# Relational graph convolution layer with batch norm, ReLU and row normalisation

A Trainium2 kernel in raw Bass, and a series of changes to it. Each change is traced through the code, then its result is given.

Edges are taken in chunks of 128, 16 chunks to a group and two groups to a pair. For each chunk GpSimd gathers source rows for an 18-slot ring, the vector engine builds a weighted one-hot over seven node slots times 65 relations, and the tensor engine multiplies the two into one of six PSUM banks. The first six slots are evacuated into `agg`, and `add_carry` adds the seventh to the first node column of the next chunk. `transform` multiplies a pair by the relation weights into `tb[p % 2]`, and `add_group` adds each half into `H`, which starts from the root product. Counting semaphores order the engines, and a flag selects a general path for inputs that do not fit the windows.

## The inputs

The reference program's inputs, by name, type and shape:

~~~text
x: float32 [6250, 128]
src: int32 [200000]
dst: int32 [200000]
edge_type_65: int32 [200000]
L0_gnn_W_rel: float32 [65, 128, 128]
L0_gnn_W_root: float32 [128, 128]
L0_gnn_bias: float32 [128]
L0_gnn_W_res: float32 [128, 128]
L0_gnn_b_res: float32 [128]
L0_gnn_gamma: float32 [128]
L0_gnn_beta: float32 [128]
~~~

## The kernel

This version passes the check below. Parts that the changes do not touch are left out, as marked.

~~~python
from contextlib import ExitStack
import concourse.bass as bass
from concourse import mybir
import numpy as np
F32 = mybir.dt.float32
F32R = mybir.dt.float32r
BF16 = mybir.dt.bfloat16
F16 = mybir.dt.float16
I32 = mybir.dt.int32
ALU = mybir.AluOpType
ACT = mybir.ActivationFunctionType
AX = mybir.AxisListType
ENG = mybir.EngineType
P = 128
GC = 16
TC = 128
SLOTS = 6
WIN = 72
HALO = 64
SB = 16
RING = 18
NOH = 10
NPS = 6
HI_AHEAD = 12
LO_AHEAD = 4
UP = 6
CMAX = 12
TFIRST = 4
CARRY_LAG = 11
CREG = 8
PE_CMP = 70
DVE_READ = 36
DVE_SEG = 40
DVE_CMP = 76
DVE_SUM = 94
DVE_W = 96
WARM = 20
DROWS = 3
PE_ROWS = 108
DVE_COLS = 114
PE_OFFS = 116
DVE_OFFS = 122
SCALE = 27720.0
EPS = 1e-5
CLAMPED = "the offsets are clamped to the aggregation region when they are made"
def ceil_div(a, b):
    return -(-a // b)
def gnn(nc, x, src, dst, et, w_rel, w_root, bias, w_res, b_res, gamma, beta, out):
    N, F = x.shape
    E = src.shape[0]
    R = w_rel.shape[0]
    assert F == P and w_rel.shape[1] == P and w_rel.shape[2] == P
    NCH = ceil_div(E, P)
    ELAST = E - (NCH - 1) * P
    G = ceil_div(NCH, GC)
    NPAIR = G // 2
    NTL = ceil_div(NCH, TC)
    NR = NCH - (NTL - 1) * TC
    GT = TC // GC
    GLAST = ceil_div(NR, GC)
    assert G % 2 == 0 and NTL >= 2 and NPAIR >= 3 and 0 < ELAST < P
    W6 = SLOTS * R
    OW = (SLOTS + 1) * R + 1
    GN = WIN + SLOTS
    PREG = 2 * GN * R
    XT = N // P
    NREM = N - XT * P
    assert XT % 4 == 0 and 0 < NREM
    XPIECE = XT // 4
    NROOT = XT // 4 + 1
    IW = OW // 3
    assert OW == 3 * IW
    HB = 2 * IW
    NBLK = ceil_div(N, HB)
    HW = 2 * HALO + P
    EW = HALO + P
    GK = 2048
    NGK = E // GK
    GREM = E - NGK * GK
    assert ELAST == HALO and HALO % SB == 0
    NT = ceil_div(N, P)
    NLAST = N - (NT - 1) * P
    BG = 7
    assert BG - DROWS == 4
    NB = NT // BG
    assert NB * BG == NT and NB > 3
    BNC = 250
    assert N % BNC == 0
    EARLY = N // BNC - 1
    LAST_G = 2 * (NPAIR - 1)
    xtab = nc.dram_tensor("xtab", (N, 2 * F), F32, kind="Internal").ap()
    hinit = nc.dram_tensor("hinit", (P, N), F32, kind="Internal").ap()
    def last_of_group(c):
        return c % GC == GC - 1 or c == NCH - 1
    def carries(n):
        return n - ceil_div(n, GC)
    def pair_len(p):
        return min(2 * GC, NCH - p * 2 * GC)
    def row_loads(t):
        return 8 + 5 * t if t < NTL - 1 else 8 + 5 * (NTL - 2) + 7
    with ExitStack() as ctx:
        def sb(name, shape, dt):
            return ctx.enter_context(nc.sbuf_tensor(name, shape, dt))
        def pb(name, shape, dt):
            return ctx.enter_context(nc.psum_tensor(name, shape, dt))
        def sem(name):
            return ctx.enter_context(nc.semaphore(name))
        wsb = sb("wsb", [P, R * F], F32)
        agg = sb("agg", [P, 2 * PREG], F32)
        H = sb("H", [P, N + WIN], F32)
# ... lines 111 to 135 left out
        NFL = 2 * NTL + NTL * GT
# ... lines 137 to 155 left out
        NS = 3
# ... lines 157 to 161 left out
        XST = (XT + 1) * 2 * F
# ... lines 163 to 171 left out
        WLO = R - RING
# ... lines 173 to 197 left out
        NCMP = 2 * HALO // SB
        NXT = len(xTs)
        assert 2 * NXT == NPS and UP <= NROOT and UP * 4 <= 2 * XPIECE and XPIECE == 4 * NXT and NCMP == 8
        assert UP == NPS and 4 * (NROOT - UP) + 3 <= 2 * GC
        CNT_PAIR = PE_CMP // (2 * GC)
        TURN_PAIR = PE_ROWS // (2 * GC)
# ... lines 204 to 207 left out
        assert PE_CMP + 2 * NCMP <= DVE_SUM and DVE_OFFS // (2 * GC) == TURN_PAIR and PE_ROWS % (2 * GC) > 10
        def pair_of_count(t):
            return (t - 1) * TC // (2 * GC) + CNT_PAIR
        def pair_of_turn(t):
            return (t - 1) * TC // (2 * GC) + TURN_PAIR
        rows_in = sem("rows_in")
# ... lines 214 to 234 left out
        turn_ps = sem("turn_ps")
        colsT_rdy = sem("colsT_rdy")
        offc_rdy = sem("offc_rdy")
        off_ps = sem("off_ps")
        offs_rdy = sem("offs_rdy")
        oh_rdy = sem("oh_rdy")
        gath = [sem(f"gath{s}") for s in range(RING)]
        agg_ps = sem("agg_ps")
        evac = sem("evac")
        carried = sem("carried")
        root_tr = sem("root_tr")
        root_xT = sem("root_xT")
        root_ps = sem("root_ps")
        root_h = sem("root_h")
        wsum_rdy = sem("wsum_rdy")
        up_h = sem("up_h")
        hinit_out = sem("hinit_out")
        trans_ps = sem("trans_ps")
        h_add = sem("h_add")
# ... lines 254 to 290 left out
        def root_x(b):
            return xTs[b % NXT if b < UP else b % 2]
        def root_bank(b):
            return (ps[b % NXT], ps[NXT + b % NXT]) if b < UP else (tb[0], tb[1])
        def root_nodes(b):
            if b < NROOT - 1:
                o = H[:, 0:XT * P].rearrange("o (p t) -> o t p", t=XT)[:, 4 * b:4 * b + 4, :]
                return o, root_bank(b)[1][:].rearrange("o (t p) -> o t p", p=P)
            return H[:, XT * P:N], root_bank(b)[1][:, 0:NREM]
        def rows_ps(b, t):
            return last_banks[2 * (b % NS) + t // 4][:, t % 4 * P:(t % 4 + 1) * P]
        def col(c, n=1):
            return cols[:, c:c + n]
        def tc(c):
            return tcol[:, c:c + 1]
        def colvec(a):
            return a.rearrange("(p a) -> p a", a=1)
        def registers(ap, engine, hi):
            return nc.values_load_multi_w_load_instructions(
                ap, engines=[engine], min_val=0, max_val=hi, skip_runtime_bounds_check_because=CLAMPED)[1]
        def both_paths(eng, fast, general):
            eng.wait_ge(flag_rdy, 1)
            bad = eng.value_load(flag[0:1, 0:1], min_val=0, max_val=P)
            with eng.If(bad == 0):
                fast()
            with eng.Else():
                general()
        def each_chunk(eng, one_chunk):
            with eng.Fori(0, NCH - 1) as i:
                one_chunk(i, P)
            one_chunk(NCH - 1, ELAST)
        GMM = ceil_div(R, 4)
        def rows_in_sbuf(c):
            return xg[c % RING]
        def agg_group(g):
            base, n = (g // 2 % 2) * PREG, (g % 2) * GN
            return agg[:, base:base + PREG].rearrange("f (r n) -> f r n", r=R)[:, :, n:n + GN]
        @block.sync
        def _(sp):
            def load_rows(t):
                a, n = t * TC * P, TC * P
                def rows(vec, lo, hi):
                    return vec[lo:hi].rearrange("(c e) -> c e", e=P)
                if t == 0:
                    sp.dma_start(dend[:], dst[E - 1:E].rearrange("(a e) -> a e", a=1).to_broadcast([P, 1])).then_inc(rows_in, 16)
                if t < NTL - 1:
                    sp.dma_start(srcr[:], rows(src, a, a + n)).then_inc(rows_in, 16)
                    for tile, vec in ((dsth, dst), (eth, et)):
                        if t == 0:
                            sp.dma_start(tile[0:1, HALO:P], vec[0:HALO].rearrange("(a e) -> a e", a=1)).then_inc(rows_in, 16)
                            sp.dma_start(tile[1:TC, 0:P], rows(vec, HALO, n - HALO)).then_inc(rows_in, 16)
                        else:
                            sp.dma_start(tile[:, 0:P], rows(vec, a - HALO, a - HALO + n)).then_inc(rows_in, 16)
                        sp.dma_start(tile[:, P:HW], rows(vec, a + HALO, a + HALO + n)).then_inc(rows_in, 16)
                    return
                m = NR - 1
                b = a + m * P
                sp.dma_start(srcr[0:m, :], rows(src, a, b)).then_inc(rows_in, 16)
                sp.dma_start(srcr[m:m + 1, 0:ELAST], src[b:E].rearrange("(a e) -> a e", a=1)).then_inc(rows_in, 16)
                for tile, vec in ((dsth, dst), (eth, et)):
                    sp.dma_start(tile[0:NR, 0:P], rows(vec, a - HALO, E)).then_inc(rows_in, 16)
                    sp.dma_start(tile[0:m, P:HW], rows(vec, a + HALO, E)).then_inc(rows_in, 16)
                sp.dma_start(dsth[m:m + 1, P:HW], dpad[0:1, :]).then_inc(rows_in, 16)
            sp.wait_ge(cleared, 3)
# ... lines 355 to 365 left out
            for q in range(5):
                sp.wait_ge(lo_rdy, q + 1)
                sp.wait_ge(hi_rdy, q + 1)
                if q < 4:
                    lo, hi = q * XPIECE, (q + 1) * XPIECE
                    sp.dma_start(xtab[0:XT * P, :].rearrange("(p t) f -> p t f", t=XT)[:, lo:hi, :],
                                 pieces[:, lo:hi, :]).then_inc(tab_out if q < 3 else tab_rest, 16)
                else:
                    sp.dma_start(xtab[XT * P:N, :], pieces[0:NREM, XT, :]).then_inc(tab_rest, 16)
# ... lines 375 to 377 left out
            load_rows(1)
            sp.wait_ge(first_lo, RING)
            sp.dma_start(wsb[:, WLO * F:R * F].rearrange("p (r f) -> p r f", f=F),
                         w_rel[WLO:R].rearrange("r p f -> p r f")).then_inc(w_in, 16)
            sp.wait_ge(up_h, UP)
            sp.wait_ge(root_h, NROOT - UP)
            sp.dma_start(hinit, H[:, 0:N]).then_inc(hinit_out, 16)
            for t in range(2, NTL):
                sp.wait_ge(raw_free, t)
                load_rows(t)
            def fast():
                pass
            def general():
                sp.wait_ge(hinit_out, 16)
                sp.wait_ge(h_add, 2 * (NPAIR - 2))
                sp.dma_start(H[:, 0:N], hinit).then_inc(g_hin, 16)
                def one_chunk(i, n):
                    sp.wait_ge(g_turn, i + 1)
                    sp.sem_inc(sp_turn)
                    for k, a in enumerate((src, dst, et)):
                        sp.dma_start(gint[0:n, k:k + 1],
                                     a[bass.ds(i * P, n)].rearrange("(p a) -> p a", a=1)).then_inc(g_in, 16)
                    def block(j, m, lo):
                        sp.wait_ge(g_used, i * (NGK + 1) + j + 1)
                        sp.sem_inc(sp_turn)
                        for tile, vec in ((gdst, dst), (get, et)):
                            sp.dma_start(tile[:, 0:m], vec[lo].rearrange("(a e) -> a e", a=1).to_broadcast([P, m])
                                         ).then_inc(g_blk, 16)
                    with sp.Fori(0, NGK) as j:
                        block(j, GK, bass.ds(j * GK, GK))
                    block(NGK, GREM, slice(NGK * GK, E))
                each_chunk(sp, one_chunk)
            sp.wait_ge(trans_ps, NPAIR - 1)
            sp.dma_start(xin[:, 0:NT - 1, :],
                         x[0:(NT - 1) * P, :].rearrange("(t p) f -> p t f", p=P)).then_inc(xr_in, 16)
            sp.dma_start(xin[0:NLAST, NT - 1, :], x[(NT - 1) * P:N, :]).then_inc(xr_in, 16)
            both_paths(sp, fast, general)
            def rows(a, b, n):
                return a[b * BG * P:b * BG * P + n * P, :].rearrange("(t p) f -> p t f", p=P)
            for b in range(NB):
# ... lines 418 to 420 left out
                if b < NB - 1:
                    sp.dma_start(rows(out, b, BG), oo[s]).then_inc(o_out[s], 16)
                else:
                    sp.dma_start(rows(out, b, BG - 1), oo[s][:, 0:BG - 1, :]).then_inc(o_out[s], 16)
                    sp.dma_start(out[(NT - 1) * P:N, :], oo[s][0:NLAST, BG - 1, :]).then_inc(o_out[s], 16)
            sp.wait_ge(o_out[(NB - 1) % 2], 16 * ((NB + 1) // 2 + 1))
            sp.wait_ge(o_out[NB % 2], 16 * (NB // 2))
        @block.gpsimd
        def _(pool):
# ... lines 430 to 433 left out
            nc.gpsimd.memset(ones[:], 1.0).then_inc(consts, 1)
            pool.wait_ge(consts, 1)
            nc.gpsimd.affine_select(out=ident[:], in_=ones[:], compare_op=ALU.is_equal, fill=0.0, base=0,
                                    pattern=[[-1, P]], channel_multiplier=1).then_inc(consts, 1)
# ... lines 438 to 442 left out
            for s in range(2):
                nc.gpsimd.affine_select(out=sell[s][:], in_=ones[:, 0:GT], compare_op=ALU.is_equal, fill=0.0,
                                        base=1 - GC, pattern=[[-GC, GT]], channel_multiplier=1).then_inc(consts, 1)
            pool.wait_ge(consts, 6)
            nc.gpsimd.affine_select(out=sell[1][:, GLAST - 1:GLAST], in_=ones[:, 0:1], compare_op=ALU.is_equal,
                                    fill=0.0, base=1 - NR, pattern=[[0, 1]], channel_multiplier=1).then_inc(consts, 1)
            nc.gpsimd.memset(H[:, N:N + WIN], 0.0).then_inc(consts, 1)
            nc.gpsimd.iota(iota3[:], [[IW, 3], [1, IW + 1]], base=0, channel_multiplier=0,
                           allow_small_or_imprecise_dtypes=True).then_inc(consts, 1)
            nc.gpsimd.memset(rest, 0.0).then_inc(consts, 1)
            nc.gpsimd.memset(head, 0.0).then_inc(consts, 1)
            pool.wait_ge(src_rdy, 1)
            for c in range(RING):
                pool.indirect_dma_start(
                    out=first_x[:, c, :], out_offset=None, in_=x,
                    in_offset=bass.IndirectOffsetOnAxis(ap=srcT[0][:, c:c + 1], axis=0)).then_inc(gath[c], 16)
            pool.wait_ge(tab_out, 16 * 3)
            pool.wait_ge(tab_rest, 16 * 2)
            for c in range(RING, NCH):
                t, k = c // TC, c % TC
                if k == 0:
                    pool.wait_ge(colsT_rdy, t + 1)
                pool.wait_ge(agg_ps, c - RING + 1)
                pool.indirect_dma_start(
                    out=xg[c % RING][:], out_offset=None, in_=xtab.bitcast(F32R),
                    in_offset=bass.IndirectOffsetOnAxis(ap=srcT[t % 2][:, k:k + 1], axis=0)).then_inc(gath[c % RING], 16)
            def fast():
                pass
            def general():
                def one_chunk(i, n):
                    pool.wait_ge(g_in, 48 * (i + 1))
                    pool.sem_inc(pool_turn)
                    pool.indirect_dma_start(
                        out=gx[:], out_offset=None, in_=x,
                        in_offset=bass.IndirectOffsetOnAxis(ap=gint[:, 0:1], axis=0)).then_inc(g_x, 16)
                each_chunk(pool, one_chunk)
            both_paths(pool, fast, general)
        @block.tensor
        def _(pe):
            def sum_matches(t, j):
                q, h = j // 2, j % 2
                pe.wait_ge(cmp_rdy, t * NCMP + j + 1)
                if j == 0 and t == 0:
                    pe.wait_ge(identb_rdy, 1)
                if j == 0 and t >= 1:
                    pe.wait_ge(h_add, 2 * (pair_of_count(t) - 1))
                for g in range(h * SB // 8, (h + 1) * SB // 8):
                    for back in range(2):
                        step = EW - 1 if back else EW
                        at = HALO - 1 - q * SB if back else HALO
                        full = same[:]
                        rows = bass.AP(tensor=full.tensor, offset=full.offset + at + 4 * g * step,
                                       ap=[list(full.ap[0]), [step, 4], [1, P]])
                        ins = nc.tensor.matmul(tally[:].rearrange("p (k e) -> p k e", e=P), identb[:], rows,
                                               start=(j == 0 and g == 0 and back == 0),
                                               stop=(j == NCMP - 1 and g == SB // 4 - 1 and back == 1))
                ins.then_inc(cmp_used, 1)
            def turn_rows(t):
                pe.wait_ge(rows_rdy, t + 1)
                if t >= 1:
                    pe.wait_ge(offs_rdy, t)
                    pe.wait_ge(h_add, 2 * (pair_of_turn(t) - 1))
                nc.tensor.transpose(turn[:, 0:P], vrow[:], ident[:])
                nc.tensor.transpose(turn[:, P:2 * P], segr[:], ident[:])
                if t >= 1:
                    nc.tensor.transpose(turn[:, 2 * P:3 * P], srcf[:], ident[:])
                nc.tensor.matmul(turn[:, 3 * P:3 * P + 1], sel[:], tc(T_B), start=True, stop=True).then_inc(turn_ps, 1)
            def turn_offsets(t):
                pe.wait_ge(offc_rdy, t + 1)
                nc.tensor.matmul(turn[0:1, 0:P], tc(T_OFF2), ident[:], start=True, stop=True)
                nc.tensor.matmul(turn[0:1, P:P + GT], tc(T_B), self_[:], start=True, stop=True)
                nc.tensor.matmul(turn[:, 2 * P:2 * P + GT], lastm[:], sell[t == NTL - 1][:], start=True,
                                 stop=True).then_inc(off_ps, 1)
            def root_transpose(b):
# ... lines 517 to 521 left out
                if b == UP:
                    pe.wait_ge(offs_rdy, 1)
                    for q in range(2, 5):
                        pe.wait_ge(x_in[q], 16)
# ... lines 526 to 529 left out
                for k in range(n):
                    ins = nc.tensor.transpose(root_bank(b)[0][:, k * P:(k + 1) * P], xnat[:, 4 * b + k, :], ident[:])
                ins.then_inc(root_tr, 1)
            def root_product(b):
                n = 4 if b < NROOT - 1 else 1
# ... lines 535 to 538 left out
                if b > UP:
                    pe.wait_ge(root_h, b - UP)
                pe.wait_ge(root_xT, b + 1)
                nc.tensor.matmul(root_bank(b)[1][:, 0:n * P], wsum[:], root_x(b)[:, 0:n * P], start=True,
                                 stop=True).then_inc(root_ps, 1)
            def aggregate(c):
# ... lines 545 to 547 left out
                else:
                    pe.wait_ge(gath[c % RING], 16 * (c // RING + 1))
                pe.wait_ge(oh_rdy, c + 1)
                if c < NXT:
                    pe.wait_ge(root_xT, UP - NXT + c + 1)
                elif c < NPS:
                    pe.wait_ge(up_h, UP - NPS + c + 1)
                else:
                    pe.wait_ge(evac, c - NPS + 1)
                    pe.wait_ge(carried, carries(c - NPS + 2))
                for part in range(2):
                    rows = rows_in_sbuf(c)[:, part * F:(part + 1) * F]
                    ins = nc.tensor.matmul(ps[c % NPS][:, 0:OW], rows, onehot[o][:], start=(part == 0), stop=(part == 1))
                ins.then_inc(agg_ps, 1)
            def pair_rhs(p, r):
                a = (p % 2) * PREG
                return agg[:, a:a + PREG].rearrange("f (r g n) -> f r g n", r=R, g=2)[:, r, :, 0:WIN]
            def transform(p, lo, hi):
                if lo == 0:
                    pe.wait_ge(evac, min((p + 1) * 2 * GC, NCH))
                    pe.wait_ge(carried, carries(min((p + 1) * 2 * GC, NCH)))
                    if p == 0:
                        pe.wait_ge(w_in, 32)
                    if p == 1:
                        pe.wait_ge(root_h, NROOT - UP)
                    if p >= 2:
                        pe.wait_ge(h_add, 2 * (p - 1))
                    for t in range(1, NTL):
                        if p == pair_of_turn(t):
                            pe.wait_ge(offs_rdy, t + 1)
                        if p == pair_of_count(t):
                            pe.wait_ge(count_rdy, t + 1)
                o = tb[p % 2][:, 0:2 * WIN].rearrange("o (g n) -> o g n", g=2)
                for r in range(lo, hi):
                    ins = nc.tensor.matmul(o, wsb[:, r * F:(r + 1) * F], pair_rhs(p, r), start=(r == 0), stop=(r == R - 1))
                if hi == R:
                    ins.then_inc(trans_ps, 1)
            pe.wait_ge(consts, 7)
            pe.wait_ge(srcf_rdy, 1)
            nc.tensor.transpose(turn[:, 2 * P:3 * P], srcf[:], ident[:]).then_inc(src_ps, 1)
            sum_matches(0, 0)
            sum_matches(0, 1)
# ... lines 590 to 629 left out
            pe.wait_ge(bad_rdy, 1)
            pe.wait_ge(h_add, 2 * (NPAIR - 2))
            nc.tensor.matmul(tb[(NPAIR - 1) % 2][0:1, 0:1], col(BAD), ones[:, 0:1], start=True, stop=True).then_inc(bad_ps, 1)
            def fast():
                transform(NPAIR - 1, 0, R)
            def general():
                def one_chunk(i, n):
                    pe.wait_ge(g_x, 16 * (i + 1))
                    nc.tensor.transpose(tb[0][:, 0:P], gx[:], ident[:]).then_inc(g_tr, 1)
                    pe.wait_ge(g_xT, i + 1)
                    for q in range(GMM):
                        hi = min(512, R * F - 512 * q)
                        if q >= 1:
                            pe.wait_ge(g_st, i * GMM + q)
                        nc.tensor.matmul(ps[q % 4][:, 0:hi], gxT[:], wsb[:, 512 * q:512 * q + hi], start=True,
                                         stop=True).then_inc(g_mm, 1)
                    for b in range(NBLK):
                        pe.wait_ge(g_oh, i * NBLK + b + 1)
                        nc.tensor.matmul(tb[1][:, 0:HB], gmsg[:], goh[:, 0:HB], start=True,
                                         stop=True).then_inc(g_hp, 1)
                each_chunk(pe, one_chunk)
# ... lines 651 to 678 left out
            def root_copy(b):
                n = 4 if b < NROOT - 1 else 1
                act.wait_ge(root_tr, b + 1)
                if NXT <= b < UP:
                    act.wait_ge(root_ps, b - NXT + 1)
                if b >= UP:
                    act.wait_ge(root_ps, b - 1)
                nc.scalar.activation(root_x(b)[:, 0:n * P], root_bank(b)[0][:, 0:n * P], ACT.Copy).then_inc(root_xT, 1)
            def root_up(b):
                act.wait_ge(root_ps, b + 1)
                o, i = root_nodes(b)
                nc.scalar.activation(o, i, ACT.Identity, bias=col(BSUM), scale=1.0).then_inc(up_h, 1)
            def split(q):
                lo, hi = (q * XPIECE, (q + 1) * XPIECE) if q < 4 else (XT, XT + 1)
                act.wait_ge(x_in[q], 16)
                nc.scalar.activation(stage[:, lo:hi, 0:F], xnat[:, lo:hi, :], ACT.Copy).then_inc(hi_rdy, 1)
            def first_rows(c):
                act.wait_ge(gath[c], 16)
                nc.scalar.activation(xg[c][:, 0:F], first_x[:, c, :], ACT.Copy).then_inc(first_hi, 1)
# ... lines 698 to 738 left out
            def fast():
                pass
            def general():
                def one_chunk(i, n):
                    act.wait_ge(g_tr, i + 1)
                    nc.scalar.activation(gxT[:], tb[0][:, 0:P], ACT.Copy).then_inc(g_xT, 1)
                each_chunk(act, one_chunk)
# ... lines 746 to 749 left out
            def relu(b):
                h = H[:, b * BG * P:(b + 1) * BG * P]
                nc.scalar.activation(h, h, ACT.Relu, bias=col(SHF), scale=col(SCL)).then_inc(relu_rdy, 1)
            def root_of(b):
                act.wait_ge(lv_rdy, b + 1)
                nc.scalar.activation(lrs[:, b % NS, 1, :], lrs[:, b % NS, 0, :], ACT.Sqrt).then_inc(lstd_rdy, 1)
            def scale_rows(b):
                act.wait_ge(lnorm_rdy, b + 1)
                if b >= 2:
                    act.wait_ge(o_out[b % 2], 16 * (b // 2))
                for t in range(BG - DROWS):
                    n = NLAST if b * BG + t == NT - 1 else P
                    ins = nc.scalar.activation(oo[b % 2][0:n, t, :], rows_ps(b, t)[0:n, :], ACT.Identity,
                                               bias=lrs[0:n, b % NS, 3, t:t + 1], scale=lrs[0:n, b % NS, 2, t:t + 1])
                ins.then_inc(o_rdy, 1)
# ... lines 765 to 774 left out
        def _(dve):
            steps = [0]
            def step(ins):
                ins.then_inc(dstep, 1)
                steps[0] += 1
                return steps[0]
            def split(q):
                lo, hi = (q * XPIECE, (q + 1) * XPIECE) if q < 4 else (XT, XT + 1)
                dve.wait_ge(hi_rdy, q + 1)
                nc.vector.scalar_tensor_tensor(out=stage[:, lo:hi, F:2 * F], in0=xnat[:, lo:hi, :], scalar=1.0,
                                               in1=stage[:, lo:hi, 0:F], op0=ALU.mult,
                                               op1=ALU.subtract).then_inc(lo_rdy, 1)
            def first_rest(c):
                dve.wait_ge(first_hi, c + 1)
                nc.vector.scalar_tensor_tensor(out=xg[c][:, F:2 * F], in0=first_x[:, c, :], scalar=1.0,
                                               in1=xg[c][:, 0:F], op0=ALU.mult, op1=ALU.subtract).then_inc(first_lo, 1)
# ... lines 791 to 808 left out
            def segments_of(t, wide_at, prod_at, rise_at):
# ... lines 810 to 818 left out
                nc.vector.scalar_tensor_tensor(out=move[:], in0=eth[:, HALO:EW], scalar=float(W6), in1=segr[:],
                                               op0=ALU.add, op1=ALU.subtract).then_inc(raw_free, 1)
                dve.wait_ge(dstep, rise_at)
                nc.vector.tensor_scalar(flags[:, 2 * t + 1:2 * t + 2], tc(T_RISE), float(SLOTS), None, ALU.is_gt)
# ... lines 823 to 827 left out
            def shifted(s, n, w):
                full = rel[:]
                return bass.AP(tensor=full.tensor, offset=full.offset + s, ap=[list(full.ap[0]), [1, n], [1, w]])
            def compare(t, j):
                h, n = j % 2, SB // 2
                lo = HALO - (j + 1) * n
                o = same[:, h * n * EW:(h + 1) * n * EW].rearrange("p (k e) -> p k e", e=EW)[:, :, lo:EW]
                here = rel[:, lo:EW].rearrange("p (a e) -> p a e", a=1).to_broadcast([P, n, EW - lo])
                if t * NCMP + j >= 2:
                    dve.wait_ge(cmp_used, t * NCMP + j - 1)
                nc.vector.scalar_tensor_tensor(out=o, in0=here, scalar=1.0, in1=shifted(lo + j * n + 1, n, EW - lo),
                                               op0=ALU.mult, op1=ALU.is_equal).then_inc(cmp_rdy, 1)
            def count(t):
                dve.wait_ge(cmp_used, (t + 1) * NCMP)
                nc.vector.tensor_reduce(ncnt[:], tally[:].rearrange("p (k e) -> p e k", e=P), AX.X,
                                        ALU.add).then_inc(count_rdy, 1)
            def weights(t, low_at):
                dve.wait_ge(count_rdy, t + 1)
# ... lines 846 to 856 left out
            def columns_of(t):
                s = t % 2
                dve.wait_ge(turn_ps, t + 1)
                if t >= 2:
                    dve.wait_ge(agg_ps, TC * (t - 1))
                nc.vector.tensor_copy(vT[s][:], turn[:, 0:P])
                ins = nc.vector.tensor_copy(segT[s][:], turn[:, P:2 * P])
                if t >= 1:
                    ins = nc.vector.tensor_copy(srcT[s][:], turn[:, 2 * P:3 * P])
                ins.then_inc(colsT_rdy, 1)
                at = step(nc.vector.tensor_copy(tc(T_BG), turn[:, 3 * P:3 * P + 1]))
                dve.wait_ge(dstep, at)
# ... lines 869 to 871 left out
                nc.vector.tensor_scalar(tc(T_OFF2), tc(T_OFF), 0.0, float(WIN - 1), ALU.max, ALU.min)
                nc.vector.tensor_scalar(lastm[:], ones[:], tc(T_LASTG), None, ALU.mult).then_inc(offc_rdy, 1)
            def offsets_of(t):
                s, lo, hi = t % 2, t * GT, (t + 1) * GT
                dve.wait_ge(off_ps, t + 1)
                if t >= 2:
                    dve.wait_ge(evac, TC * (t - 1))
                nc.vector.tensor_copy(offrow[s][:], turn[0:1, 0:P])
                nc.vector.tensor_copy(brow[0:1, lo:hi], turn[0:1, P:P + GT])
# ... lines 881 to 883 left out
                    nc.vector.tensor_scalar(flags[0:1, NFL:NFL + 1], turn[0:1, at:at + 1], float(EARLY * BNC), None,
                                            ALU.is_lt)
                nc.vector.tensor_scalar(flags[:, 2 * NTL + lo:2 * NTL + hi], turn[:, 2 * P:2 * P + GT], float(WIN - 1),
                                        None, ALU.is_gt).then_inc(offs_rdy, 1)
            def one_hot(c):
                t, k, o = c // TC, c % TC, c % NOH
                if k == 0:
                    dve.wait_ge(colsT_rdy, t + 1)
                if c >= NOH:
                    dve.wait_ge(agg_ps, c - NOH + 1)
                nc.vector.tensor_scalar(onehot[o][:].rearrange("p (a b) -> p a b", a=3), iota3[:, :, 0:IW], segT[t % 2][:, k:k + 1], vT[t % 2][:, k:k + 1],
                                        ALU.is_equal, ALU.mult).then_inc(oh_rdy, 1)
            offs = [()]
            def add_carry(c):
                t, k = c // TC, c % TC
                if k % CREG == 0:
                    dve.wait_ge(offs_rdy, t + 1)
                    offs[0] = registers(offrow[t % 2][0:1, k:k + CREG], ENG.DVE, WIN - 1)
                if c % GC == 0:
                    return
                dve.wait_ge(evac, c + 1)
                first = agg_group(c // GC)[:, :, bass.ds(offs[0][k % CREG], 1)]
                over = ps[(c - 1) % NPS][:, W6:W6 + R].rearrange("f (r n) -> f r n", n=1)
                nc.vector.scalar_tensor_tensor(out=first, in0=over, scalar=1.0, in1=first, op0=ALU.mult,
                                               op1=ALU.add).then_inc(carried, 1)
            def root_add(b):
                dve.wait_ge(root_ps, b + 1)
                o, i = root_nodes(b)
                nc.vector.tensor_scalar(o, i, col(BSUM), None, ALU.add).then_inc(root_h, 1)
            def add_group(g):
                p, s = g // 2, g % 2
                dve.wait_ge(trans_ps, p + 1)
                if g == 0:
                    dve.wait_ge(up_h, UP)
                    dve.wait_ge(root_h, NROOT - UP)
                    dve.wait_ge(hinit_out, 16)
                else:
                    dve.wait_ge(h_add, g)
                base = registers(brow[0:1, g:g + 1], ENG.DVE, N - 1)[0]
                nc.vector.scalar_tensor_tensor(out=tmph[:, s, :], in0=iota3[:, 0, 0:WIN], scalar=lastg[:, g:g + 1],
                                               in1=tb[p % 2][:, s * WIN:(s + 1) * WIN], op0=ALU.is_le,
                                               op1=ALU.mult).then_inc(h_tmp, 1)
                dve.wait_ge(h_tmp, g + 1)
                h = H[:, bass.ds(base, WIN)]
                nc.vector.scalar_tensor_tensor(out=h, in0=tmph[:, s, :], scalar=1.0 / SCALE, in1=h, op0=ALU.mult,
                                               op1=ALU.add).then_inc(h_add, 1)
            nc.vector.memset(flags[:, NFL:NFL + 1], 0.0)
            dve.wait_ge(consts, 7)
# ... lines 932 to 941 left out
            for q in range(HALO // SB):
# ... lines 943 to 945 left out
                if q == 1:
                    dve.wait_ge(small_in, 64)
                    dve.wait_ge(wroot_in, 32)
                    bsum_at = step(nc.vector.tensor_tensor(col(BSUM), col(B_BIAS), col(B_RES), ALU.add))
                    nc.vector.tensor_tensor(wsum[:], wroot[:], wres[:], ALU.add).then_inc(wsum_rdy, 1)
            split(4)
            count(0)
            weights(0, low_at)
            columns_of(0)
            for c in range(LO_AHEAD):
                first_rest(c)
            offsets_of(0)
            dve.wait_ge(consts, 9)
            dve.wait_ge(dstep, bsum_at)
            for c in range(NCH):
                p, i, t, k = c // (2 * GC), c % (2 * GC), c // TC, c % TC
                one_hot(c)
                if c >= CARRY_LAG:
                    add_carry(c - CARRY_LAG)
                if c + LO_AHEAD < RING:
                    first_rest(c + LO_AHEAD)
                if 10 <= c < 10 + 4 * (NROOT - UP) and c % 4 == 2:
                    root_add(UP + (c - 10) // 4)
                if p >= 2 and i in (6, 10):
                    add_group(2 * (p - 2) + (i == 10))
                if t + 1 < NTL:
                    if k == DVE_READ:
                        wide_at, prod_at, rise_at = rows_of(t + 1)
                    if k == DVE_SEG:
                        low_at, seg_at = segments_of(t + 1, wide_at, prod_at, rise_at)
                    if DVE_CMP <= k < DVE_CMP + 2 * NCMP and k % 2 == 0:
                        compare(t + 1, (k - DVE_CMP) // 2)
# ... lines 978 to 981 left out
                    if k == DVE_COLS:
                        columns_of(t + 1)
                    if k == DVE_OFFS:
                        offsets_of(t + 1)
                if c == NCH - GC:
                    dve.wait_ge(offs_rdy, NTL)
                    at = step(nc.vector.tensor_reduce(tcol[:, 10:11], flags[:], AX.X, ALU.max))
                    dve.wait_ge(dstep, at)
                    nc.vector.tensor_scalar(col(BAD), tcol[:, 10:11], 0.0, None, ALU.is_gt).then_inc(bad_rdy, 1)
            for c in range(NCH - CARRY_LAG, NCH):
                add_carry(c)
            dve.wait_ge(bad_ps, 1)
            nc.vector.tensor_copy(flag[:], tb[(NPAIR - 1) % 2][0:1, 0:1]).then_inc(flag_rdy, 1)
            def block_stats(lo, hi):
                for c in range(lo, hi):
                    nc.vector.bn_stats(bst[:, c, :], H[:, c * BNC:(c + 1) * BNC]).then_inc(bn_step, 1)
            def fast():
                for g in range(2 * (NPAIR - 2), LAST_G):
                    add_group(g)
                dve.wait_ge(h_add, LAST_G)
                block_stats(0, EARLY)
                for g in range(LAST_G, G):
                    add_group(g)
                dve.wait_ge(h_add, G)
                block_stats(EARLY, N // BNC)
            def general():
                NST = 8
                dve.wait_ge(agg_ps, NCH)
                dve.wait_ge(evac, NCH)
                dve.wait_ge(carried, carries(NCH))
                dve.wait_ge(g_hin, 16)
                nc.vector.tensor_scalar(gblk, iota3[:, 0, 0:NBLK], -float(HB), None, ALU.mult).then_inc(g_used, 1)
                def reset():
                    nc.vector.memset(gint[:, 0:1], 0)
                    nc.vector.memset(gint[:, 1:2], -1000)
                    nc.vector.memset(gint[:, 2:3], 1000).then_inc(g_turn, 1)
                reset()
                def one_chunk(i, n):
                    st = i * NST
                    dve.wait_ge(g_in, 48 * (i + 1))
                    nc.vector.tensor_copy(gcol[:, 0:1], gint[:, 2:3]).then_inc(g_step, 1)
                    nc.vector.tensor_copy(gcol[:, 1:2], gint[:, 1:2]).then_inc(g_step, 1)
                    nc.vector.scalar_tensor_tensor(out=gkey, in0=gint[:, 1:2], scalar=float(R), in1=gint[:, 2:3],
                                                   op0=ALU.mult, op1=ALU.add).then_inc(g_step, 1)
                    dve.wait_ge(g_step, st + 3)
                    nc.vector.tensor_scalar(gdl, gblk, gcol[:, 1:2], None, ALU.add).then_inc(g_step, 1)
                    for j in range(NGK + 1):
                        m = GK if j < NGK else GREM
                        dve.wait_ge(g_blk, 32 * (i * (NGK + 1) + j + 1))
                        nc.vector.scalar_tensor_tensor(out=gkeys[:, 0:m], in0=gdst[:, 0:m], scalar=float(R),
                                                       in1=get[:, 0:m], op0=ALU.mult, op1=ALU.add).then_inc(g_key, 1)
                        dve.wait_ge(g_key, i * (NGK + 1) + j + 1)
                        nc.vector.tensor_scalar(gjunk[:, 0:m], gkeys[:, 0:m], gkey, 0.0, ALU.is_equal, ALU.add,
                                                accum_out=gcnt[:, j:j + 1]).then_inc(g_used, 1)
                        dve.wait_ge(g_used, i * (NGK + 1) + j + 2)
                    nc.vector.tensor_reduce(gcol[:, 2:3], gcnt, AX.X, ALU.add).then_inc(g_step, 1)
                    dve.wait_ge(g_step, st + 5)
                    nc.vector.tensor_scalar(gcol[:, 5:6], gcol[:, 2:3], 1.0, None, ALU.max).then_inc(g_step, 1)
                    dve.wait_ge(g_step, st + 6)
                    nc.vector.reciprocal(gcol[:, 3:4], gcol[:, 5:6]).then_inc(g_step, 1)
                    dve.wait_ge(g_step, st + 7)
                    nc.vector.tensor_scalar(grel, iota3[:, 0, 0:R], gcol[:, 0:1], gcol[:, 3:4], ALU.is_equal,
                                            ALU.mult).then_inc(g_step, 1)
                    dve.wait_ge(g_step, st + 8)
                    dve.wait_ge(g_step, st + 6)
                    adds = R - GMM
                    r = a = 0
                    for q in range(GMM):
                        dve.wait_ge(g_mm, i * GMM + q + 1)
                        m = min(4, R - 4 * q)
                        for k in range(m):
                            part = ps[q % 4][:, k * F:(k + 1) * F]
                            if r == 0:
                                ins = nc.vector.tensor_scalar(gmsg[:], part, grel[:, 0:1], None, ALU.mult)
                            else:
                                if k == 0:
                                    dve.wait_ge(g_st, i * GMM + q)
                                else:
                                    dve.wait_ge(g_msg, i * adds + a)
                                ins = nc.vector.scalar_tensor_tensor(out=gmsg[:], in0=part, scalar=grel[:, r:r + 1],
                                                                     in1=gmsg[:], op0=ALU.mult, op1=ALU.add)
                            r += 1
                            if k == m - 1:
                                ins.then_inc(g_st, 1)
                            else:
                                ins.then_inc(g_msg, 1)
                                a += 1
                    dve.wait_ge(g_st, (i + 1) * GMM)
                    for b in range(NBLK):
                        w = min(HB, N - HB * b)
                        nc.vector.tensor_scalar(goh[:, 0:HB].rearrange("p (a b) -> p a b", a=2), iota3[:, 0:2, 0:IW], gdl[:, b:b + 1], None,
                                                ALU.is_equal).then_inc(g_oh, 1)
                        dve.wait_ge(g_hp, i * NBLK + b + 1)
                        h = H[:, HB * b:HB * b + w]
                        nc.vector.tensor_tensor(h, h, tb[1][:, 0:w], ALU.add).then_inc(g_h, 1)
                    dve.wait_ge(g_h, (i + 1) * NBLK)
                    reset()
# ... lines 1079 to 1096 left out
            def row_scales(b):
                s = b % NS
                dve.wait_ge(lstd_rdy, b + 1)
                nc.vector.reciprocal(lrs[:, s, 2, :], lrs[:, s, 1, :]).then_inc(row_step, 1)
                step[0] += 1
                dve.wait_ge(row_step, step[0])
                nc.vector.scalar_tensor_tensor(out=lrs[:, s, 3, :], in0=lmv[:, s, :, 0], scalar=-1.0,
                                               in1=lrs[:, s, 2, :], op0=ALU.mult, op1=ALU.mult).then_inc(lnorm_rdy, 1)
# ... lines 1105 to 1136 left out
            def fast_and_tail():
                fast()
                tail()
            def general_and_tail():
                general()
                block_stats(0, N // BNC)
                tail()
            both_paths(dve, fast_and_tail, general_and_tail)
_INS = ['x', 'src', 'dst', 'edge_type_65', 'L0_gnn_W_rel', 'L0_gnn_W_root', 'L0_gnn_bias', 'L0_gnn_W_res',
        'L0_gnn_b_res', 'L0_gnn_gamma', 'L0_gnn_beta']
def kernel(**inputs):
# ... lines 1148 to 1153 left out
    for name in _INS:
        a = _np.ascontiguousarray(inputs[name])
        arrays[f"in_{name}_dram"] = a
        args.append(nc.dram_tensor(f"in_{name}_dram", a.shape, _mybir.dt.from_np(a.dtype), kind="ExternalInput").ap())
    args.append(nc.dram_tensor("out_0_dram", inputs["x"].shape, _mybir.dt.float32, kind="ExternalOutput").ap())
# ... lines 1159 to 1162 left out
~~~

## The check

Each version is built for the chip and then run in the instruction-level simulator with its race detector on. The run must end, and the outputs must be finite and agree with the reference within bounds. A version can fail by a data race (a PSUM bank conflict among them), a semaphore race, a deadlock, NaN or inf, wrong values, a read of memory that it has not written, or a refusal by the build. The simulator fills memory that was never written with NaN and refuses most reads of bytes that still belong to an earlier tile.

## Change 1, to the kernel above

~~~diff
--- before.py
+++ after.py
@@ -554,7 +554,8 @@
                     pe.wait_ge(up_h, UP - NPS + c + 1)
                 else:
                     pe.wait_ge(evac, c - NPS + 1)
-                    pe.wait_ge(carried, carries(c - NPS + 2))
+                    if c - NPS >= 1:
+                        pe.wait_ge(carried, carries(c - NPS + 2))
                 for part in range(2):
                     rows = rows_in_sbuf(c)[:, part * F:(part + 1) * F]
                     ins = nc.tensor.matmul(ps[c % NPS][:, 0:OW], rows, onehot[o][:], start=(part == 0), stop=(part == 1))
@@ -964,8 +965,8 @@
                     add_carry(c - CARRY_LAG)
                 if c + LO_AHEAD < RING:
                     first_rest(c + LO_AHEAD)
-                if 10 <= c < 10 + 4 * (NROOT - UP) and c % 4 == 2:
-                    root_add(UP + (c - 10) // 4)
+                if 6 <= c < 6 + 4 * (NROOT - UP) and c % 4 == 2:
+                    root_add(UP + (c - 6) // 4)
                 if p >= 2 and i in (6, 10):
                     add_group(2 * (p - 2) + (i == 10))
                 if t + 1 < NTL:
~~~

The change skips the tensor engine's wait on `carried` in `aggregate` for chunk `NPS`, and starts the `root_add` calls four chunks earlier. Two things are to be checked: whether `aggregate(NPS)` overwrites `ps[0]` only after `add_carry(1)` has read its overflow columns, and whether `root_ps` can reach each count `root_add` awaits without the tensor engine needing vector work queued behind that wait.

`add_carry(1)` reads `ps[0][:, W6:W6 + R]`, the overflow of chunk 0. `CARRY_LAG` places it at `c = 12`, and it waits for `evac` 2. `aggregate(6)` writes columns `0:OW` of `ps[0]`. Its wait was `carries(2)` = 2 - 1 = 1, the increment of `add_carry(1)`. Now `c - NPS` is 0, the guard skips that wait, and `evac` 1 and `oh_rdy` 7 do not stand for the carry.

`root_add(6)` at `c = 6` waits for `root_ps` 7 and `root_add(7)` at `c = 10` for 8. `root_product(7)` waits for `root_h` 1, queued earlier, and `root_xT` 8, whose `root_copy(7)` waits for `root_ps` 6. These waits need no later vector work. No printed wait of `aggregate(6)` now needs vector work queued after `one_hot(6)`.

The evacuation that raises `evac` to 7 then reads bank 0 too. `add_carry(1)` waits only for `evac` 2, and nothing orders its read of `ps[0]` against that one. The Trainium skill's PSUM page counts two engines' reads of one bank and quadrant as a collision. The columns would also hold chunk 6's overflow.

Verdict: it fails with a data race.

Result: the version failed with a data race.

~~~text
PsumBankConflict: PSUM bank conflict (core 0): DVE READ(ps0) and the earlier Activation READ(ps0) both use PSUM bank 0, partitions 0-31, and nothing orders them: the earlier instruction is Activation instruction #45 and engine DVE is only synchronized with Activation instructions through #42. Two engines may not access one 2048-byte PSUM bank within the same 32-partition quadrant at the same time, reads included and whether or not their bytes overlap (here partitions 0-127 on Activation and 0-127 on DVE): the bank is one single-ported RAM per partition and the hardware does not arbitrate. On trn2 the NEFF runs to completion and NRT reports TRAINIUM_NC_ERROR_TYPE_PSUM_COLLISION (NRT_EXEC_COMPLETED_WITH_ERR, code 1004), a colliding read can return corrupted data and a colliding Activation or DVE write is mostly dropped; measured for every pairing of a PE write, an Activation read or write and a DVE read or write in one block, clean across quadrants and across banks. Order the two with a semaphore wait, or put them on different banks. (neuron-cc's scheduler fences such pairs, in a pass concourse does not run; Tile serializes the accesses to each PSUM bank.)
[cut]
~~~

## Change 2, to the kernel above

This one passes the check and is taken as given; a later change starts from it.

~~~diff
--- before.py
+++ after.py
@@ -25,9 +25,7 @@
 LO_AHEAD = 4
 UP = 6
 CMAX = 12
-TFIRST = 4
-CARRY_LAG = 11
-CREG = 8
+TFIRST = 7
 PE_CMP = 70
 DVE_READ = 36
 DVE_SEG = 40
@@ -92,8 +90,6 @@
     hinit = nc.dram_tensor("hinit", (P, N), F32, kind="Internal").ap()
     def last_of_group(c):
         return c % GC == GC - 1 or c == NCH - 1
-    def carries(n):
-        return n - ceil_div(n, GC)
     def pair_len(p):
         return min(2 * GC, NCH - p * 2 * GC)
     def row_loads(t):
@@ -241,7 +237,6 @@
         gath = [sem(f"gath{s}") for s in range(RING)]
         agg_ps = sem("agg_ps")
         evac = sem("evac")
-        carried = sem("carried")
         root_tr = sem("root_tr")
         root_xT = sem("root_xT")
         root_ps = sem("root_ps")
@@ -462,7 +457,7 @@
                 t, k = c // TC, c % TC
                 if k == 0:
                     pool.wait_ge(colsT_rdy, t + 1)
-                pool.wait_ge(agg_ps, c - RING + 1)
+                pool.wait_ge(agg_ps, c - RING + 2)
                 pool.indirect_dma_start(
                     out=xg[c % RING][:], out_offset=None, in_=xtab.bitcast(F32R),
                     in_offset=bass.IndirectOffsetOnAxis(ap=srcT[t % 2][:, k:k + 1], axis=0)).then_inc(gath[c % RING], 16)
@@ -554,10 +549,18 @@
                     pe.wait_ge(up_h, UP - NPS + c + 1)
                 else:
                     pe.wait_ge(evac, c - NPS + 1)
-                    pe.wait_ge(carried, carries(c - NPS + 2))
+                w = OW if last_of_group(c) else W6
+                carried = c % GC > 0
                 for part in range(2):
                     rows = rows_in_sbuf(c)[:, part * F:(part + 1) * F]
-                    ins = nc.tensor.matmul(ps[c % NPS][:, 0:OW], rows, onehot[o][:], start=(part == 0), stop=(part == 1))
+                    ins = nc.tensor.matmul(ps[c % NPS][:, 0:w], rows, onehot[o][:, 0:w], start=(part == 0),
+                                           stop=(part == 1 and not carried))
+                if carried:
+                    o = (c - 1) % NOH
+                    for part in range(2):
+                        rows = rows_in_sbuf(c - 1)[:, part * F:(part + 1) * F]
+                        ins = nc.tensor.matmul(ps[c % NPS][:, 0:R + 1], rows, onehot[o][:, W6:W6 + R + 1], start=False,
+                                               stop=(part == 1))
                 ins.then_inc(agg_ps, 1)
             def pair_rhs(p, r):
                 a = (p % 2) * PREG
@@ -565,7 +568,6 @@
             def transform(p, lo, hi):
                 if lo == 0:
                     pe.wait_ge(evac, min((p + 1) * 2 * GC, NCH))
-                    pe.wait_ge(carried, carries(min((p + 1) * 2 * GC, NCH)))
                     if p == 0:
                         pe.wait_ge(w_in, 32)
                     if p == 1:
@@ -890,22 +892,9 @@
                 if k == 0:
                     dve.wait_ge(colsT_rdy, t + 1)
                 if c >= NOH:
-                    dve.wait_ge(agg_ps, c - NOH + 1)
+                    dve.wait_ge(agg_ps, c - NOH + 2)
                 nc.vector.tensor_scalar(onehot[o][:].rearrange("p (a b) -> p a b", a=3), iota3[:, :, 0:IW], segT[t % 2][:, k:k + 1], vT[t % 2][:, k:k + 1],
                                         ALU.is_equal, ALU.mult).then_inc(oh_rdy, 1)
-            offs = [()]
-            def add_carry(c):
-                t, k = c // TC, c % TC
-                if k % CREG == 0:
-                    dve.wait_ge(offs_rdy, t + 1)
-                    offs[0] = registers(offrow[t % 2][0:1, k:k + CREG], ENG.DVE, WIN - 1)
-                if c % GC == 0:
-                    return
-                dve.wait_ge(evac, c + 1)
-                first = agg_group(c // GC)[:, :, bass.ds(offs[0][k % CREG], 1)]
-                over = ps[(c - 1) % NPS][:, W6:W6 + R].rearrange("f (r n) -> f r n", n=1)
-                nc.vector.scalar_tensor_tensor(out=first, in0=over, scalar=1.0, in1=first, op0=ALU.mult,
-                                               op1=ALU.add).then_inc(carried, 1)
             def root_add(b):
                 dve.wait_ge(root_ps, b + 1)
                 o, i = root_nodes(b)
@@ -960,12 +949,10 @@
             for c in range(NCH):
                 p, i, t, k = c // (2 * GC), c % (2 * GC), c // TC, c % TC
                 one_hot(c)
-                if c >= CARRY_LAG:
-                    add_carry(c - CARRY_LAG)
                 if c + LO_AHEAD < RING:
                     first_rest(c + LO_AHEAD)
-                if 10 <= c < 10 + 4 * (NROOT - UP) and c % 4 == 2:
-                    root_add(UP + (c - 10) // 4)
+                if 6 <= c < 6 + 4 * (NROOT - UP) and c % 4 == 2:
+                    root_add(UP + (c - 6) // 4)
                 if p >= 2 and i in (6, 10):
                     add_group(2 * (p - 2) + (i == 10))
                 if t + 1 < NTL:
@@ -988,8 +975,6 @@
                     at = step(nc.vector.tensor_reduce(tcol[:, 10:11], flags[:], AX.X, ALU.max))
                     dve.wait_ge(dstep, at)
                     nc.vector.tensor_scalar(col(BAD), tcol[:, 10:11], 0.0, None, ALU.is_gt).then_inc(bad_rdy, 1)
-            for c in range(NCH - CARRY_LAG, NCH):
-                add_carry(c)
             dve.wait_ge(bad_ps, 1)
             nc.vector.tensor_copy(flag[:], tb[(NPAIR - 1) % 2][0:1, 0:1]).then_inc(flag_rdy, 1)
             def block_stats(lo, hi):
@@ -1008,7 +993,6 @@
                 NST = 8
                 dve.wait_ge(agg_ps, NCH)
                 dve.wait_ge(evac, NCH)
-                dve.wait_ge(carried, carries(NCH))
                 dve.wait_ge(g_hin, 16)
                 nc.vector.tensor_scalar(gblk, iota3[:, 0, 0:NBLK], -float(HB), None, ALU.mult).then_inc(g_used, 1)
                 def reset():
~~~

## Change 3, on top of change 2

~~~diff
--- before.py
+++ after.py
@@ -384,7 +384,7 @@
                 pass
             def general():
                 sp.wait_ge(hinit_out, 16)
-                sp.wait_ge(h_add, 2 * (NPAIR - 2))
+                sp.wait_ge(h_add, NPAIR - 2)
                 sp.dma_start(H[:, 0:N], hinit).then_inc(g_hin, 16)
                 def one_chunk(i, n):
                     sp.wait_ge(g_turn, i + 1)
@@ -457,7 +457,7 @@
                 t, k = c // TC, c % TC
                 if k == 0:
                     pool.wait_ge(colsT_rdy, t + 1)
-                pool.wait_ge(agg_ps, c - RING + 2)
+                pool.wait_ge(agg_ps, c - RING + 1)
                 pool.indirect_dma_start(
                     out=xg[c % RING][:], out_offset=None, in_=xtab.bitcast(F32R),
                     in_offset=bass.IndirectOffsetOnAxis(ap=srcT[t % 2][:, k:k + 1], axis=0)).then_inc(gath[c % RING], 16)
@@ -480,7 +480,7 @@
                 if j == 0 and t == 0:
                     pe.wait_ge(identb_rdy, 1)
                 if j == 0 and t >= 1:
-                    pe.wait_ge(h_add, 2 * (pair_of_count(t) - 1))
+                    pe.wait_ge(h_add, pair_of_count(t) - 1)
                 for g in range(h * SB // 8, (h + 1) * SB // 8):
                     for back in range(2):
                         step = EW - 1 if back else EW
@@ -496,7 +496,7 @@
                 pe.wait_ge(rows_rdy, t + 1)
                 if t >= 1:
                     pe.wait_ge(offs_rdy, t)
-                    pe.wait_ge(h_add, 2 * (pair_of_turn(t) - 1))
+                    pe.wait_ge(h_add, pair_of_turn(t) - 1)
                 nc.tensor.transpose(turn[:, 0:P], vrow[:], ident[:])
                 nc.tensor.transpose(turn[:, P:2 * P], segr[:], ident[:])
                 if t >= 1:
~~~

The change halves the `h_add` thresholds in `sum_matches`, `turn_rows` and the general path's reload of `H`, and lowers the gather's `agg_ps` threshold by one. Two things are to be checked: whether each gather into `xg[c % RING]` follows the last matmul that reads its old rows, and whether the new `h_add` thresholds order those three places after the `add_group` work they must follow.

In the version it starts from, `aggregate(c)` reads `rows_in_sbuf(c - 1)` for its carry matmuls whenever `c % GC > 0`. The gather of chunk 18 writes `xg[0]`, which holds chunk 0's rows, and `aggregate(1)` is their last reader. The threshold for `c = 18` is now 18 - 18 + 1 = 1. The increment that meets it comes from `aggregate(0)`. The waits on `tab_out` and `tab_rest` concern only the table. Nothing orders the gather after the carry matmuls of `aggregate(1)`.

The reload of `H` still follows all adds: its queue first waits for `flag_rdy`, which needs `bad_ps`, and the matmul behind that waits for `h_add` `2 * (NPAIR - 2)`. `sum_matches(1, 0)` waits for `compare(1, 0)` at `c = 76`, queued on the vector engine after `add_group(1)` at `c = 74`. `turn_rows(1)` now asks for 2 increments where `pair_of_turn(1)` = 3 called for 4, so its own line no longer covers groups 2 and 3.

That weaker line concerns adds at `c = 102` and `c = 106`. The gather of chunk 18 comes long before, and its write races with the tensor engine's read of `xg[0]`.

Verdict: it fails with a data race.

Result: the version failed with a data race.

~~~text
RaceCondition: Single-core race (core 0)
WRITE(xg0) without proper synchronization with prior op READ(xg0) which is PE instruction #78, but this WRITE is only synchronized with PE instructions through #71. The current op is SDMA packets on SWDGE queue 0 (qPoolDynamic) engines 0,1,2,3,4,5,6,7,8,9,10,11,12,13,14,15 (#18 on engine 0).
Prior Instruction I-6705 :  PE Matmult out=[dt.float32@ps1_set:[[512, 128], [1, 66]]] in=[dt.float32r@onehot0_set+390:[[456, 128], [1, 66]], dt.float32r@xg0_set:[[256, 128], [1, 128]]] start_tensor_calc=False stop_tensor_calc=False tile_size=(128, 128) tile_position=(0, 0) 
[cut]
~~~

## Change 4, to the kernel above

~~~diff
--- before.py
+++ after.py
@@ -561,23 +561,23 @@
                 ins.then_inc(agg_ps, 1)
             def pair_rhs(p, r):
                 a = (p % 2) * PREG
-                return agg[:, a:a + PREG].rearrange("f (r g n) -> f r g n", r=R, g=2)[:, r, :, 0:WIN]
+                return agg[:, a:a + PREG].rearrange("f (r n) -> f r n", r=R)[:, r, 0:WIN]
             def transform(p, lo, hi):
                 if lo == 0:
-                    pe.wait_ge(evac, min((p + 1) * 2 * GC, NCH))
-                    pe.wait_ge(carried, carries(min((p + 1) * 2 * GC, NCH)))
+                    pe.wait_ge(evac, min((p + 1) * GC, NCH))
+                    pe.wait_ge(carried, carries(min((p + 1) * GC, NCH)))
                     if p == 0:
                         pe.wait_ge(w_in, 32)
                     if p == 1:
                         pe.wait_ge(root_h, NROOT - UP)
                     if p >= 2:
-                        pe.wait_ge(h_add, 2 * (p - 1))
+                        pe.wait_ge(h_add, p - 1)
                     for t in range(1, NTL):
                         if p == pair_of_turn(t):
                             pe.wait_ge(offs_rdy, t + 1)
                         if p == pair_of_count(t):
                             pe.wait_ge(count_rdy, t + 1)
-                o = tb[p % 2][:, 0:2 * WIN].rearrange("o (g n) -> o g n", g=2)
+                o = tb[p % 2][:, 0:WIN]
                 for r in range(lo, hi):
                     ins = nc.tensor.matmul(o, wsb[:, r * F:(r + 1) * F], pair_rhs(p, r), start=(r == 0), stop=(r == R - 1))
                 if hi == R:
~~~

The change makes `transform` read and write one `WIN`-wide block per call instead of two, and lowers its `evac`, `carried` and `h_add` thresholds. Two things are to be checked: whether `transform` writes every column of `tb[p % 2]` that `add_group` reads for both values of `s`, and whether the lowered `h_add` threshold protects `tb[p % 2]` until `add_group` has read it.

`add_group(g)` takes `p, s = g // 2, g % 2` and reads `tb[p % 2][:, s * WIN:(s + 1) * WIN]`: columns 0:72 for an even group, 72:144 for an odd one. `agg_group` puts the odd group of a pair 78 columns behind the even one within each relation's 156. The new `pair_rhs` takes `[:, r, 0:WIN]` of those 156, so it reaches the even group only, and `o` is `tb[p % 2][:, 0:WIN]`. No call of `transform` reads an odd group or writes columns 72:144.

For `p = 2` the wait is now `h_add` 1, while both adds of pair 0 make 2, so this line alone leaves `tb[0]` open to `add_group(1)`. The vector queue holds `add_group(1)` at `c = 74`, and a transform queued after `aggregate(75)` stands behind it through `oh_rdy`.

The missing half does not depend on timing. `trans_ps` still rises once per pair, so `add_group(1)`, `add_group(3)` and every odd group proceed. They add what earlier users such as `root_transpose` and `root_product` left in the `tb` banks, and they do not bring the odd groups' messages into `H`. The fast path normalises that `H`, so the outputs are wrong.

Verdict: it gives wrong values.

Result: the version gave wrong values.

~~~text
output 0 (6250, 128): relative error 3.773e-01 (under 2e-2 is asked for); farthest at (641, 22): 1.4306567907333374 for 5.692080020904541
~~~
